# A change to a kernel

A Trainium2 kernel in Tile. Each change is traced through the code before it is run; then its result is given, and at the end why.

## The inputs

From the reference program:

~~~python
kernel_name = 'mk_conv_preact_d4_conv_nchw192_6d5073'
~~~

The reference program's inputs, by name, type and shape:

~~~text
x: float32 [2, 192, 96, 96]
L0_conv_w_reduce: float32 [180, 192]
L0_conv_b_reduce: float32 [180]
L0_conv_w_offset: float32 [360, 180]
L0_conv_b_offset: float32 [360]
L0_conv_w_dcnw: float32 [180, 180, 3, 3]
L0_conv_b_dcnw: float32 [180]
L0_conv_w_dcnh: float32 [180, 180, 3, 3]
L0_conv_b_dcnh: float32 [180]
L0_conv_w_expand: float32 [192, 180]
L0_conv_b_expand: float32 [192]
L0_conv_w_attn: float32 [2, 180]
L0_conv_b_attn: float32 [2]
L1_conv_merge_w: float32 [192, 192, 1, 1]
L1_conv_merge_b: float32 [192]
L2_conv_Wk: float32 [192, 192]
L2_conv_Wv: float32 [192, 192]
L2_conv_Wr: float32 [192, 192]
L2_conv_Wo: float32 [192, 192]
L2_conv_ln_g: float32 [192]
L2_conv_ln_b: float32 [192]
L2_conv_w_decay: float32 [192]
L2_conv_u: float32 [192]
L3_conv_W_in: float32 [768, 192]
L3_conv_conv_w: float32 [384, 1, 4]
L3_conv_conv_b: float32 [384]
L3_conv_W_x: float32 [44, 384]
L3_conv_W_dt: float32 [384, 12]
L3_conv_b_dt: float32 [384]
L3_conv_A_log: float32 [384, 16]
L3_conv_D: float32 [384]
L3_conv_W_out: float32 [192, 384]
~~~

## The kernel

This version passes the check below. Parts that the changes do not touch are left out, as marked.

~~~python
from contextlib import ExitStack
import concourse.bass as bass
from concourse import mybir
from concourse.masks import make_identity
F32 = mybir.dt.float32
I32 = mybir.dt.int32
AF = mybir.ActivationFunctionType
ALU = mybir.AluOpType
AX = mybir.AxisListType
PSUM = bass.MemoryType.PSUM
DRAM = bass.MemoryType.DRAM
B, C, H, W = 2, 192, 96, 96
HW = H * W
P = 128
CH = 96
CM, MH = 180, 90
G, CG, KK = 10, 18, 9
# ... lines 18 to 42 left out
DI, NST, DTR = 384, 16, 12
ND = DI // P
# ... lines 45 to 48 left out
class Net:
# ... lines 50 to 67 left out
    def gn(self, layer, b, stats):
# ... lines 69 to 71 left out
        with tc.tile_pool(name=f"gn{layer}{b}", bufs=1) as sm, tc.tile_pool(
            name=f"gnp{layer}{b}", bufs=1, space=PSUM
        ) as ps:
# ... lines 75 to 82 left out
            nc.vector.tensor_tensor(d, mv[:, :, 0], mean, ALU.subtract)
# ... lines 84 to 97 left out
    def stats_of(self, src, b, stats):
        nc, tc = self.nc, self.tc
        with tc.tile_pool(name=f"st{b}", bufs=4 - 2 * b) as sb:
# ... lines 101 to 109 left out
    def layer0(self, x, out):
        nc, tc, ins = self.nc, self.tc, self.ins
        new = [self.new_stats(1, b) for b in range(B)]
        with ExitStack() as ctx:
            wp = ctx.enter_context(tc.tile_pool(name="w0", bufs=1))
# ... lines 115 to 125 left out
            with tc.tile_pool(name="wn0", bufs=1) as wn:
# ... lines 127 to 130 left out
                with tc.tile_pool(name="wb0", bufs=1) as wb:
                    wall, bias = self.reduce_constants(wb, xp_d, o_d)
                    with tc.tile_pool(name="r0", bufs=4) as sb, tc.tile_pool(
# ... lines 134 to 148 left out
                    with tc.tile_pool(name="r1", bufs=2) as sb:
# ... lines 150 to 155 left out
                with tc.tile_pool(name="m0", bufs=1) as sm:
# ... lines 157 to 174 left out
            with tc.tile_pool(name="e0", bufs=3) as sb, tc.tile_pool(
                name="e0s", bufs=1
            ) as sm, tc.tile_pool(name="e0p", bufs=5, space=PSUM) as ps, tc.tile_pool(
# ... lines 178 to 199 left out
    def reduce_constants(self, wn, xp_d, o_d):
# ... lines 201 to 203 left out
        with tc.tile_pool(name="wr0", bufs=1) as wr, tc.tile_pool(
# ... lines 205 to 340 left out
    def near_constants(self, wn, at_d):
# ... lines 342 to 344 left out
        with tc.tile_pool(name="pl0", bufs=1) as tmp:
# ... lines 346 to 365 left out
            for kind, (rows, columns) in enumerate(TILES):
# ... lines 367 to 371 left out
                for a, (v, n) in enumerate(((row, rows), (column, columns))):
# ... lines 373 to 377 left out
                    nc.vector.tensor_tensor(inner[:, a : a + 1], v, first, ALU.subtract)
# ... lines 379 to 400 left out
            for kind, (t0, n) in enumerate(((0, nt), (nt, 3), (nt + 3, 4))):
                for a in range(2):
                    nc.vector.tensor_tensor(
                        where[:, t0 : t0 + n, 2 * a : 2 * a + 2],
                        at[:, kind, 2 * a : 2 * a + 2].unsqueeze(1).to_broadcast([P, n, 2]),
                        corner[:, a, t0 : t0 + n].unsqueeze(2).to_broadcast([P, n, 2]),
# ... lines 407 to 464 left out
    def near0(self, b, xp_d, o_d, u_d, f_d, sums, far, top, con, aside):
        nc, tc = self.nc, self.tc
        with ExitStack() as ctx:
            sb = ctx.enter_context(tc.tile_pool(name=f"n0{b}", bufs=2))
            s1 = ctx.enter_context(tc.tile_pool(name=f"n0s{b}", bufs=1))
# ... lines 470 to 474 left out
            tot = s1.tile([P, NO, STRIPS + 1], F32, name="tot")
            lst = s1.tile([P, NT, 8], F32, name="lst")
            origin = FRAME - REACH
            def positions(kind, tile, y0, x0):
# ... lines 479 to 503 left out
                away = s1.tile([P, 2, NS], F32, name="away")
                nc.scalar.activation(away, u, AF.Abs, bias=con["mid"])
                yield
                out = s1.tile([P, NS], F32, name="out")
# ... lines 508 to 513 left out
            def hats(u, l, ng):
# ... lines 515 to 517 left out
                nc.gpsimd.tensor_tensor(
# ... lines 519 to 521 left out
                    ALU.subtract,
# ... lines 523 to 550 left out
            def turn(sp):
                n = 2 * KK
                st = ss.tile([P, n, LT], F32, name="st")
                for i, q0 in enumerate(range(0, n, 4)):
# ... lines 555 to 564 left out
                    else:
                        nc.scalar.copy(st[:, q0 : q0 + m], pt[:, :m])
# ... lines 567 to 571 left out
            def sample(sts, xw, l, kind, parts, patches, vals):
# ... lines 573 to 582 left out
                for i in range(min(4, len(patches))):
# ... lines 584 to 612 left out
                    for e in range(2):
                        to = outs[e][: nh * 64]
                        if kind == 2:
                            to = to[:, :, vr : vr + together * nr]
                            to = to.rearrange("p s (j r) c -> p j s (r c)", j=together)
                            nc.scalar.copy(
# ... lines 619 to 624 left out
                        wide = together * ncol
                        nc.scalar.copy(
                            to[:, :, vr : vr + nr, vc : vc + wide],
                            pvs[e][: nh * 64, : together * w].rearrange(
                                "p (s r c) -> p s r c", r=nr, c=wide
                            ),
                        )
            def gathered(main, more, n, l, vals, parts):
# ... lines 633 to 645 left out
                if l < 2:
# ... lines 647 to 663 left out
                    wide, groups = 2 * size, [(0, [to[0], to[0]], 32 * 2 * size)]
                else:
# ... lines 666 to 671 left out
                    wide, groups = size, [
# ... lines 673 to 676 left out
                for cv in range(2):
                    for high in range(2):
# ... lines 679 to 684 left out
                        for lane, starts, apart in groups:
                            lane += 64 * high
                            nc.sync.dma_start(
                                out=more[lane : lane + CG, :, slot * third : slot * third + w],
                                in_=bass.AP(
                                    to.tensor,
                                    starts[cv].offset + s0,
                                    [[wide, CG], [apart, nh], [1, w]],
# ... lines 693 to 783 left out
            fa = s1.tile([P, 3, 10, W + 4], F32, name="fa")
            nc.gpsimd.memset(fa, 0.0)
            ed = s1.tile([P, 3, H + 4, 4], F32, name="ed")
            roles = [
                [
                    s1.tile([P, (2 if l < 2 else 1) * KK * HW1], F32, name=f"val{l}{e}")
# ... lines 790 to 793 left out
            mores = [s1.tile([P, 2 * KK * HW1], F32, name=f"more{i}") for i in range(2)]
# ... lines 795 to 855 left out
            xws, us, hs, sps = {}, {}, {}, []
# ... lines 857 to 859 left out
            def hatted(k):
                n, l = stages[k]
                return hats(us[n], l, 1 + (l < 2))
# ... lines 863 to 870 left out
            for n in range(2):
                us[n] = next(wheres[n])
# ... lines 873 to 897 left out
            for k, (n, l) in enumerate(stages):
# ... lines 899 to 945 left out
                if l == 1:
                    us[n + 2] = next(where, None)
# ... lines 948 to 953 left out
            total = s1.tile([P, NO], F32, name="total")
# ... lines 955 to 965 left out
            more = s1.tile([P, 2], F32, name="more")
# ... lines 967 to 980 left out
            m1 = s1.tile([P, 1], F32, name="m1")
# ... lines 982 to 984 left out
            m2 = s1.tile([1, 1], F32, name="m2")
# ... lines 986 to 990 left out
            none = s1.tile([P, 1], F32, name="none")
            nc.vector.tensor_scalar(none, pm[:, 0:1], -1.0, 1.0, ALU.mult, ALU.add)
            nc.vector.tensor_scalar(top, top, none, None, ALU.mult)
    def far0(self, b, xp_d, o_d, f_d, sums_d):
        nc, tc, ins = self.nc, self.tc, self.ins
        S = G * KK
        with ExitStack() as ctx:
            wp = ctx.enter_context(tc.tile_pool(name=f"w0f{b}", bufs=1))
# ... lines 999 to 1039 left out
            with tc.For_i(0, HW // P, 1) as ti:
# ... lines 1041 to 1074 left out
                nc.vector.tensor_tensor(lof, lof, over, ALU.subtract)
                d = sb.tile([P, 2, 2, NS], F32, name="d")
                nc.vector.tensor_tensor(
                    d[:, :, 1], pos.rearrange("p (a s) -> p a s", a=2), lo, ALU.subtract
# ... lines 1079 to 1094 left out
                for cv in range(2):
# ... lines 1096 to 1117 left out
                    for i0 in range(0, KCH, 4):
# ... lines 1119 to 1126 left out
                        nc.scalar.copy(vT[:c, i0 : i0 + n, :], pt[:c, :n, :])
# ... lines 1128 to 1161 left out
    def missed0(self, top, at_d, u_d, xp_d, sm, found):
# ... lines 1163 to 1187 left out
        def floor(x):
            lo = new(x.shape[2:])
            nc.vector.tensor_copy(lo, whole(x))
            return both(lo, both(lo, x, ALU.is_gt), ALU.subtract)
# ... lines 1192 to 1266 left out
        part = [None, both(pos, low, ALU.subtract)]
# ... lines 1268 to 1279 left out
        for a, k in enumerate((ky, kx)):
            nc.vector.scalar_tensor_tensor(
                out[:, :, a], where[:, :, 2 * a], 1.0, k, ALU.add, ALU.subtract
# ... lines 1283 to 1315 left out
            got = sm.tile([P, 4, CW], F32, name="got")
# ... lines 1317 to 1358 left out
    def prepare0(self, b, sums, found, wex, wat, bat, sm, pa, parts):
# ... lines 1360 to 1395 left out
        nc.vector.tensor_scalar(lg, lg, top, None, ALU.subtract)
# ... lines 1397 to 1404 left out
        nc.vector.tensor_tensor(top, at[:, 0:1], at[:, 1:2], ALU.subtract)
# ... lines 1406 to 1426 left out
        T = 512
# ... lines 1428 to 1482 left out
    def layer1(self, x, out, stats):
        nc, tc = self.nc, self.tc
        R = 16
        T = R * W
        new = [self.new_stats(2, b) for b in range(B)]
        gns = [self.gn(1, b, stats[b]) for b in range(B)]
        with tc.tile_pool(name="w1", bufs=1) as wp, tc.tile_pool(
            name="l1", bufs=2
        ) as sb, tc.tile_pool(name="l1p", bufs=4, space=PSUM) as ps:
            wm = self.load_halves("w_merge", C, wp)
            bm = self.load("b_merge", [CH, 2], pool=wp)
            for b in range(B):
                for r in range(0, H, R):
# ... lines 1496 to 1511 left out
                    for k in range(2):
# ... lines 1513 to 1523 left out
                        nc.vector.scalar_tensor_tensor(
# ... lines 1525 to 1529 left out
                            ALU.subtract,
                        )
                        nc.vector.tensor_tensor(t[:, k], t[:, k], pair[:, 1:, 1:], ALU.subtract)
# ... lines 1533 to 1562 left out
    def layer2(self, x, out, stats):
        nc, tc, ins = self.nc, self.tc, self.ins
        T = 512
# ... lines 1566 to 1570 left out
        with ExitStack() as ctx:
            wp = ctx.enter_context(tc.tile_pool(name="w2", bufs=1))
            sb = ctx.enter_context(tc.tile_pool(name="l2", bufs=2))
            s3 = ctx.enter_context(tc.tile_pool(name="l2s", bufs=3))
            s4 = ctx.enter_context(tc.tile_pool(name="l2t", bufs=4))
            s1 = ctx.enter_context(tc.tile_pool(name="l2o", bufs=1))
# ... lines 1577 to 1743 left out
            def carry(i):
# ... lines 1745 to 1747 left out
                if (back, g) in last:
                    nc.scalar.copy(opq[:, :, first], last[back, g][:, :, end])
# ... lines 1750 to 1754 left out
            def top(i):
# ... lines 1756 to 1767 left out
                nc.vector.tensor_tensor(z, k, opq[:, 0, was], ALU.subtract)
# ... lines 1769 to 1789 left out
            def sums(i):
# ... lines 1791 to 1801 left out
                if seq[i][0]:
                    nd = s3.tile([P, 2, T], F32, name="nd")
# ... lines 1804 to 1830 left out
            def logged(i):
                nd = got[i]["nd"]
                r0 = pr.tile([P, T], F32, name="r0")
                nc.scalar.activation(r0, nd[:, 1], AF.Ln)
# ... lines 1835 to 1839 left out
            def scaled(i):
                back, c, g = seq[i]
                nd, r0 = got[i]["nd"], got[i]["r0"]
                if g == 0:
                    chunks[c] = s3.tile([P, 3, T], F32, name="h")
# ... lines 1845 to 1851 left out
            def tail(c):
                h = chunks[c]
                sq = s1.tile([P, 3, T], F32, name="sq")
# ... lines 1855 to 1872 left out
                rs = s1.tile([P, T], F32, name="rs")
                nc.scalar.activation(rs, pt, AF.Ln, bias=self.eps)
# ... lines 1875 to 1945 left out
            for i in range(n + 3):
# ... lines 1947 to 1976 left out
                if back(i - 1) and seq[i - 1][2] == 2:
                    put = spread
                    spread = [tail(seq[i - 1][1])]
# ... lines 1980 to 1983 left out
    def layer3(self, x, out, stats):
        nc, tc, ins = self.nc, self.tc, self.ins
        TM = 511
        short = HW % TM + TM
        whole = [TM] * (HW // TM - 1)
# ... lines 1989 to 1991 left out
        NQ = ND * NV
        gns = [self.gn(3, b, stats[b]) for b in range(B)]
        with ExitStack() as ctx:
            wp = ctx.enter_context(tc.tile_pool(name="w3", bufs=1))
            s1 = ctx.enter_context(tc.tile_pool(name="l3s", bufs=1))
            sb = ctx.enter_context(tc.tile_pool(name="l3", bufs=2))
            s3 = ctx.enter_context(tc.tile_pool(name="l3h", bufs=3))
# ... lines 1999 to 2001 left out
            cw = self.load("conv_w", [P, ND, 4], pool=wp)
            cb = self.load("conv_b", [P, ND], pool=wp)
            wx = wp.tile([P, ND, NBC + DTR], F32, name="wx")
# ... lines 2005 to 2015 left out
            b2 = self.load("b_dt", [P, ND], pool=wp)
            nc.vector.tensor_tensor(b2, b2, b2, ALU.add)
            alog = self.load("A_log", [P, ND, NST], pool=wp)
            dsk = self.load("D", [P, ND], pool=wp)
            w_out = self.load("w_out", [P, ND, C], ins["w_out"].rearrange("(d p) o -> p d o", p=P), wp)
# ... lines 2021 to 2027 left out
                    spread[:, v],
                    same[:, 8 * v : 8 * v + 8].unsqueeze(1).to_broadcast([P, NST, 8]),
                )
            gather = wp.tile([P, NV, 32], F32, name="gather")
            nc.vector.memset(gather, 0.0)
            for v in range(NV):
                nc.vector.tensor_reduce(
                    gather[:, v, 8 * v : 8 * v + 8],
                    self.ident.rearrange("p (n e) -> p e n", e=8),
                    axis=AX.X,
                    op=ALU.add,
                )
            own = wp.tile([P, NST], F32, name="own")
            nc.vector.tensor_reduce(
                own, self.ident.rearrange("p (n e) -> p n e", e=8), axis=AX.X, op=ALU.add
            )
            nA = wp.tile([P, ND, NV, 4], F32, name="nA")
            with tc.tile_pool(name="l3z", bufs=1, space=PSUM) as pz:
                for r in range(4):
                    at = slice(32 * r, 32 * r + 32)
                    pt = pz.tile([P, NV, ND, NST], F32, name=f"pz{r}")
                    for v in range(NV):
                        nc.tensor.matmul(
                            pt[:, v],
                            spread[at, v].rearrange("p n e -> p (n e)"),
                            alog[at],
                            start=True,
                            stop=True,
                            tile_position=(32 * r, 0),
                        )
                    one = wp.tile([P, NV, ND, NST], F32, name="one")
                    nc.vector.tensor_tensor(
                        one.rearrange("p v i n -> p (v i) n"),
                        pt.rearrange("p v i n -> p (v i) n"),
                        own.unsqueeze(1).to_broadcast([P, NV * ND, NST]),
                        ALU.mult,
                    )
                    nc.vector.tensor_reduce(
                        nA[:, :, :, r].rearrange("p i v -> p v i"), one, axis=AX.X, op=ALU.add
                    )
            nA = nA.rearrange("p i v r -> p (i v r)")
            nc.scalar.activation(nA, nA, AF.Exp)
            nc.vector.tensor_scalar(nA, nA, -1.0, None, ALU.mult)
            ps = ctx.enter_context(tc.tile_pool(name="l3p", bufs=1, space=PSUM))
            taps = wp.tile([P, ND, 4, P], F32, name="taps")
            skip = wp.tile([P, ND, P], F32, name="skip")
            for d in range(ND):
                for j in range(4):
                    nc.vector.tensor_scalar(
                        taps[:, d, j], self.ident, cw[:, d, j : j + 1], None, ALU.mult
                    )
                nc.vector.tensor_scalar(skip[:, d], self.ident, dsk[:, d : d + 1], None, ALU.mult)
            state = wp.tile([P, NQ, 4], F32, name="state")
            tail = wp.tile([P, ND, 3], F32, name="tail")
            none = wp.tile([P, 4], F32, name="none")
            nc.vector.memset(none, 0.0)
            decays = [ps.tile([P, TM + 1], F32, name=f"da{j}") for j in range(5)]
            for da in decays:
                nc.vector.memset(da[:, :1], 0.0)
            ctx.enter_context(
                tc.manual_schedule(
                    engines={
                        mybir.EngineType.PE,
                        mybir.EngineType.Activation,
                        mybir.EngineType.DVE,
                        mybir.EngineType.Pool,
                    }
                )
            )
            steps = []
            for b in range(B):
                t0 = 0
                for T in halved + whole if b == 0 else whole + halved:
                    steps.append((b, t0, T))
                    t0 += T
            ns = len(steps)
            got = {}
            spare = [da[:, 1:] for da in decays]
            def bank(T):
                if spare:
# ... lines 2108 to 2130 stand in the diff
                    for k in range(2):
                        nc.tensor.matmul(
                            pe, w_in[:, k, at : at + P], xn[:, k], start=k == 0, stop=k == 1
                        )
                    return pe
                for d in range(ND):
                    pe = project(d * P)
                    yield
                    nc.scalar.copy(xi[:, d, 3:], pe)
                    if d == ND - 1:
                        nc.scalar.copy(tail, xi[:, :, T : T + 3])
                    yield
                for d in range(ND):
                    pe = project(DI + d * P)
                    yield
                    nc.scalar.copy(zs[:, d], pe)
                    yield
                for d in range(ND):
                    pe = bank(T)
                    for j in range(4):
                        nc.tensor.matmul(
                            pe, taps[:, d, j], xi[:, d, j : j + T], start=j == 0, stop=j == 3
                        )
                    yield
                    nc.scalar.activation(us[:, d], pe, AF.Identity, bias=cb[:, d : d + 1])
                    yield
                nc.scalar.activation(zs, zs, AF.Silu)
                nc.scalar.activation(us, us, AF.Silu)
                yield
            def late(s):
                us = got[s]["us"]
                T = steps[s][2]
                xd = sb.tile([NBC + DTR, TM], F32, name="xd")[:, :T]
                pe = bank(T)
                for d in range(ND):
                    nc.tensor.matmul(
                        pe[: NBC + DTR], wx[:, d], us[:, d], start=d == 0, stop=d == ND - 1
                    )
                yield
                nc.scalar.copy(xd, pe[: NBC + DTR])
                br = dr.tile([NBC * TM], F32, name="br")[: NBC * T].rearrange("(n t) -> n t", t=T)
                nc.sync.dma_start(out=br, in_=xd[:NBC])
                rows = []
                for name, at in (("cs", 0), ("bs", NST)):
                    t = sb.tile([P, TM], F32, name=name)[:, :T]
                    one = br[at : at + NST]
                    nc.sync.dma_start(
                        out=t,
                        in_=bass.AP(one.tensor, one.offset, [[T, NST], [0, 8], [1, T]]),
                    )
                    rows.append(t)
                dl = sb.tile([P, ND, TM], F32, name="dl")[:, :, :T]
                du = s1.tile([P, ND, TM], F32, name="du")[:, :, :T]
                ud = dr.tile([ND * P * TM], F32, name="ud")[: ND * P * T]
                ud = ud.rearrange("(i v e r t) -> i v e r t", i=ND, v=NV, e=8, r=4)
                got[s].update(xd=xd, cs=rows[0], bs=rows[1], dl=dl, ud=ud)
                ln = s1.tile([P, ND, TM], F32, name="ln")[:, :, :T]
                yield
                for d in range(ND):
                    pe = bank(T)
                    nc.tensor.matmul(
                        pe, wdt[:, d * P : (d + 1) * P], xd, start=True, stop=True
                    )
                    yield
                    nc.scalar.activation(du[:, d], pe, AF.Abs, bias=b2[:, d : d + 1])
                    nc.scalar.activation(dl[:, d], pe, AF.Relu, bias=b2[:, d : d + 1])
                    yield
# ... lines 2198 to 2207 stand in the diff
                nc.gpsimd.tensor_tensor(du, dl, us, ALU.mult)
                for r in range(4):
                    nc.sync.dma_start(
                        out=ud[:, :, :, r].rearrange("i v e t -> (v e) i t"),
                        in_=du[32 * r : 32 * r + 32],
                    )
                yield
            def where(k):
                return k // NQ, k % NQ, k % NQ // NV, k % NV
            def load(k):
                s, q, i, v = where(k)
                T = steps[s][2]
                t = sc.tile([P, 4, TM + 1], F32, name="bu")[:, :, : T + 1]
                one = got[s]["ud"][i, v]
                nc.sync.dma_start(
                    out=t[:, :, 1:],
                    in_=bass.AP(one.tensor, one.offset, [[0, NST], [4 * T, 8], [1, 4 * T]]),
                )
                nc.scalar.copy(t[:, :, 0], none if steps[s][1] == 0 else state[:, q])
                got[s]["bu", q] = t
            def times_b(k):
                s, q, _, _ = where(k)
                bu = got[s]["bu", q][:, :, 1:]
                nc.gpsimd.tensor_tensor(
                    bu, bu, got[s]["bs"].unsqueeze(1).to_broadcast([P, 4, steps[s][2]]), ALU.mult
                )
            def steps_of(k):
                s, q, i, v = where(k)
                T = steps[s][2]
                das = [decays[(4 * k + r) % 5][:, : T + 1] for r in range(4)]
                for r in range(4):
                    at = slice(32 * r, 32 * r + 32)
                    nc.tensor.matmul(
                        das[r][:, 1:],
                        spread[at, v].rearrange("p n e -> p (n e)"),
                        got[s]["dl"][at, i],
                        start=True,
                        stop=True,
                        tile_position=(32 * r, 0),
                    )
                got[s]["da", q] = das
            def decay(k):
                s, q, _, _ = where(k)
                for r in range(4):
                    da = got[s]["da", q][r][:, 1:]
                    nc.scalar.activation(
                        da, da, AF.Exp, scale=nA[:, 4 * q + r : 4 * q + r + 1]
                    )
            def scan(k):
                s, q, _, _ = where(k)
                h = s3.tile([P, 4, TM + 1], F32, name="h")[:, :, : steps[s][2] + 1]
                bu = got[s]["bu", q]
                for r in range(4):
                    nc.vector.tensor_tensor_scan(
                        h[:, r], got[s]["da", q][r], bu[:, r], 0.0, ALU.mult, ALU.add
                    )
                got[s]["h", q] = h
            def keep(k):
                s, q, _, _ = where(k)
                nc.scalar.copy(state[:, q], got[s]["h", q][:, :, steps[s][2]])
            def rows_c(s):
                cc = ps.tile([P, TM], F32, name="cc")[:, : steps[s][2]]
                nc.tensor.matmul(
                    cc,
                    pick.rearrange("p n e -> p (n e)"),
                    got[s]["xd"][:NST],
                    start=True,
                    stop=True,
                )
                got[s]["cc"] = cc
            def times_c(k):
                s, q, _, _ = where(k)
                T = steps[s][2]
                hc = s3.tile([P, 3, TM], F32, name="hc")[:, :, :T]
                nc.vector.tensor_tensor(
                    hc,
                    got[s]["h", q][:, :3, 1:],
                    got[s]["cc"].unsqueeze(1).to_broadcast([P, 3, T]),
                    ALU.mult,
                )
                got[s]["hc", q] = hc
            def times_c_aside(k):
                s, q, _, _ = where(k)
                hp = s3.tile([P, TM], F32, name="hp")[:, : steps[s][2]]
                nc.gpsimd.tensor_tensor(hp, got[s]["h", q][:, 3, 1:], got[s]["cs"], ALU.mult)
                got[s]["hp", q] = hp
            def sum_of(k):
                s, q, i, v = where(k)
                if v == 0:
                    acc = ps.tile([P, TM], F32, name="acc")[:, : steps[s][2]]
                    nc.tensor.matmul(
                        acc, skip[:, i], got[s]["us"][:, i], start=True, stop=False
                    )
                    got[s]["acc"] = acc
                acc = got[s]["acc"]
                for r in range(4):
                    nc.tensor.matmul(
                        acc[32 * r : 32 * r + 32],
                        gather[:, v],
                        got[s]["hc", q][:, r] if r < 3 else got[s]["hp", q],
                        start=False,
                        stop=v == NV - 1,
                        tile_position=(0, 32 * r),
                    )
            def gate(k):
                s, q, i, v = where(k)
                if i == 0:
                    got[s]["y"] = s1.tile([P, ND, TM], F32, name="y")[:, :, : steps[s][2]]
                nc.vector.tensor_tensor(
                    got[s]["y"][:, i], got[s]["acc"], got[s]["zs"][:, i], ALU.mult
                )
            def output(s):
                b, t0, T = steps[s]
                y = got[s]["y"]
                xr = s1.tile([CH, 2, TM], F32, name="xr")[:, :, :T]
                nc.sync.dma_start(out=xr, in_=halves(x[b])[:, :, t0 : t0 + T])
                for m in range(2):
                    pe = bank(T)
                    for d in range(ND):
                        nc.tensor.matmul(
                            pe[:CH],
                            w_out[:, d, m * CH : (m + 1) * CH],
                            y[:, d],
                            start=d == 0,
                            stop=d == ND - 1,
                        )
                    yield
                    nc.vector.tensor_tensor(xr[:, m], pe[:CH], xr[:, m], ALU.add)
                    if m == 1:
                        nc.sync.dma_start(out=halves(out[b])[:, :, t0 : t0 + T], in_=xr)
                    yield
            for s, make in ((0, early), (0, late), (1, early)):
                if s < ns:
                    for _ in make(s):
                        pass
            spare.clear()
            nk = ns * NQ
            for k in range(3):
                load(k)
            for k in range(2):
                times_b(k)
            rows_c(0)
            steps_of(0)
            decay(0)
            AHEAD = {1: "late", 7: "early", 8: "early", 9: "early"}
            BEHIND = {
                0: "late",
                1: "late",
                2: "late",
                3: "out",
                4: "out",
                5: "early",
                6: "early",
                7: "early",
                8: "early",
                9: "early",
                10: "early",
            }
            running = {"out": iter(()), "late": iter(()), "early": iter(())}
            def go(name):
                next(running[name], None)
            for k in range(nk):
                s, q, _, _ = where(k)
                if q == 0 and s + 1 < ns:
                    running["late"] = late(s + 1)
                if q == 2 and s:
                    running["out"] = output(s - 1)
                if q == 3 and s + 2 < ns:
                    running["early"] = early(s + 2)
                if q in AHEAD:
                    go(AHEAD[q])
                    go(AHEAD[q])
                if k >= 2:
                    sum_of(k - 2)
# ... lines 2382 to 2387 stand in the diff
                    steps_of(k + 1)
                if q in BEHIND:
                    go(BEHIND[q])
                if k + 1 < nk:
                    decay(k + 1)
                if q in BEHIND and BEHIND[q] != "out":
                    go(BEHIND[q])
# ... lines 2395 to 2406 stand in the diff
                if k + 2 < nk:
                    times_b(k + 2)
                if k + 3 < nk:
                    load(k + 3)
                keep(k)
            sum_of(nk - 2)
            times_c_aside(nk - 1)
            sum_of(nk - 1)
            gate(nk - 1)
            for _ in output(ns - 1):
                pass
def network(tc, ins, out):
    with ExitStack() as ctx:
        net = Net(tc, ctx, ins)
        x = ins["x"]
        xs = [net.dram.tile([B, C, HW], F32, name=f"x{i}_d") for i in range(1, 4)]
        stats = net.layer0(x, xs[0])
        stats = net.layer1(xs[0], xs[1], stats)
        stats = net.layer2(xs[1], xs[2], stats)
        net.layer3(xs[2], out, stats)
def arrays_of(inputs):
    import numpy as np
    a = {k: np.asarray(v) for k, v in inputs.items()}
    l0, l1, l2, l3 = ({k[8:]: v for k, v in a.items() if k.startswith(f"L{i}_conv_")} for i in range(4))
    def col(v, n):
        return v.reshape(-1, n).T
    off = (2, G, KK, 2)
    place = np.arange(HW).reshape(-1, P).T
    tap = np.arange(2 * G * KK) % KK
    got = {
        "x": a["x"].reshape(B, C, HW),
        "w_red": l0["w_reduce"].T,
        "b_red": col(l0["b_reduce"], MH),
        "b_red_row": l0["b_reduce"],
        "w_off": l0["w_offset"].reshape(*off, CM).transpose(4, 3, 0, 1, 2).reshape(CM, 2 * NS),
        "b_off": l0["b_offset"].reshape(off).transpose(3, 0, 1, 2).reshape(2 * NS),
        "w_dcn": np.stack(
            [
                v.reshape(CM, G, CG, KK).transpose(1, 3, 2, 0).reshape(G * KK * CG, CM)
                for v in (l0["w_dcnw"], l0["w_dcnh"])
            ]
        ),
        "b_dcn": np.stack([col(l0["b_dcnw"], MH), col(l0["b_dcnh"], MH)], axis=1),
        "w_exp": l0["w_expand"].T,
        "b_exp": col(l0["b_expand"], CH),
        "w_attn": l0["w_attn"].T,
        "b_attn": l0["b_attn"],
        "w_merge": l1["merge_w"][:, :, 0, 0].T,
        "b_merge": col(l1["merge_b"], CH),
        "w_k": l2["Wk"].T,
        "w_v": l2["Wv"].T,
        "w_r": l2["Wr"].T,
        "w_o": l2["Wo"].T,
        "ln_g": col(l2["ln_g"], CH),
        "ln_b": col(l2["ln_b"], CH),
        "w_decay": col(l2["w_decay"], CH),
        "u": col(l2["u"], CH),
        "w_in": l3["W_in"].T,
        "conv_w": l3["conv_w"].reshape(ND, P, 4).transpose(1, 0, 2),
        "conv_b": col(l3["conv_b"], P),
        "w_x": l3["W_x"].T,
        "w_dt": l3["W_dt"].T,
        "b_dt": col(l3["b_dt"], P),
        "A_log": l3["A_log"].reshape(ND, P, NST).transpose(1, 0, 2),
        "D": col(l3["D"], P),
        "w_out": l3["W_out"].T,
        "c_gmat": np.kron(np.eye(16), np.full((6, 6), 1 / 6)).astype(np.float32),
        "c_taps": np.concatenate([tap // 3, tap % 3]).astype(np.float32),
        "c_groups": (np.arange(2 * G * KK) // KK % G).astype(np.float32),
        "c_place": np.stack([place // W, place % W], axis=1).astype(np.float32),
    }
    return {k: np.ascontiguousarray(v) for k, v in got.items()}
def kernel(**inputs):
    import numpy as np
    import concourse.bacc as bacc
    import concourse.tile as tile
    from concourse.bass_utils import run_bass_kernel_spmd
    nc = bacc.Bacc("TRN2", target_bir_lowering=False, num_devices=1)
    arrays = {f"in_{k}": v for k, v in arrays_of(inputs).items()}
    ins = {
        k[3:]: nc.dram_tensor(k, v.shape, mybir.dt.from_np(v.dtype), kind="ExternalInput").ap()
        for k, v in arrays.items()
    }
    out = nc.dram_tensor("out_0", (B, C, HW), mybir.dt.from_np(np.dtype("float32")), kind="ExternalOutput").ap()
    with tile.TileContext(nc) as tc:
# ... lines 2492 to 2494 left out
~~~

## The check

Each version is built for the chip and then run in the instruction-level simulator with its race detector on. The run must end, and the outputs must be finite and agree with the reference within bounds. A version can fail by a data race, a semaphore race, a deadlock, NaN or inf, wrong values, a read of memory that it has not written, or a refusal by the build. The simulator fills memory that was never written with NaN and refuses most reads of bytes that still belong to an earlier tile. Tile gives a tile its slot at its first write; tiles of one tag take their slots in the order in which the code first writes them, while other ready work may be reordered; a deadlock over slots is found when the kernel is built.

## Change 1, to the kernel above

~~~diff
--- before.py
+++ after.py
@@ -2108,23 +2108,27 @@
                     spare.append(spare.pop(0))
                     return spare[-1][:, :T]
                 return ps.tile([P, TM], F32, name="pe")[:, :T]
+            def conv_in():
+                return s1.tile([P, ND, TM + 3], F32, name="xi")
             def early(s):
                 b, t0, T = steps[s]
                 xt = s1.tile([CH, 2, TM], F32, name="xt")[:, :, :T]
                 nc.sync.dma_start(out=xt, in_=halves(x[b])[:, :, t0 : t0 + T])
+                us = s3.tile([P, ND, TM], F32, name="us")[:, :, :T]
+                zs = s3.tile([P, ND, TM], F32, name="zs")[:, :, :T]
+                wide = conv_in()
+                xi = wide[:, :, : T + 3]
+                got[s] = {"us": us, "zs": zs, "wide": wide}
+                if t0 == 0:
+                    nc.gpsimd.memset(tail, 0.0)
+                nc.scalar.copy(xi[:, :, 0:3], tail)
+                yield
                 xn = s1.tile([CH, 2, TM], F32, name="xn")[:, :, :T]
                 gs, gb = gns[b]
                 for k in range(2):
                     nc.scalar.activation(
                         xn[:, k], xt[:, k], AF.Identity, bias=gb[:, k : k + 1], scale=gs[:, k : k + 1]
                     )
-                us = s3.tile([P, ND, TM], F32, name="us")[:, :, :T]
-                zs = s3.tile([P, ND, TM], F32, name="zs")[:, :, :T]
-                xi = s1.tile([P, ND, TM + 3], F32, name="xi")[:, :, : T + 3]
-                got[s] = {"us": us, "zs": zs}
-                if t0 == 0:
-                    nc.gpsimd.memset(tail, 0.0)
-                nc.scalar.copy(xi[:, :, 0:3], tail)
                 yield
                 def project(at):
                     pe = bank(T)
@@ -2198,10 +2202,13 @@
                 nc.scalar.activation(du, du, AF.Exp, scale=-1.0)
                 nc.scalar.activation(ln, du, AF.Identity, bias=1.0)
                 yield
+                wide = got[s + 1]["wide"] if s + 1 in got else conv_in()
+                lw = wide[:, :, 3 : T + 3]
+                nc.scalar.activation(lw, ln, AF.Ln)
+                yield
                 nc.vector.scalar_tensor_tensor(du, ln, -1.0, du, ALU.add, ALU.subtract)
-                nc.scalar.activation(ln, ln, AF.Ln)
                 yield
-                nc.gpsimd.tensor_tensor(ln, ln, du, ALU.subtract)
+                nc.gpsimd.tensor_tensor(ln, lw, du, ALU.subtract)
                 yield
                 nc.gpsimd.tensor_tensor(dl, dl, ln, ALU.add)
                 yield
@@ -2382,6 +2389,8 @@
                 if q == 0 and s:
                     rows_c(s)
                 scan(k)
+                if q == 4:
+                    go("late")
                 if q in (4, 5):
                     go("out")
                 if k + 1 < nk:
@@ -2395,12 +2404,13 @@
                 if q == 3:
                     go("late")
                     go("early")
+                    go("late")
                 times_c(k)
                 if k >= 2 and (k - 2) % NV == NV - 1:
                     gate(k - 2)
-                if q in (4, 5, 6, 7):
+                if q in (5, 6, 7):
                     go("late")
-                if q == 11:
+                if q in (4, 11):
                     go("early")
                 if k:
                     times_c_aside(k - 1)
~~~

### Trace

1. The diff, hunk by hunk.
   - `conv_in()` is the one place that makes tag `xi` in `s1` (one slot, [P, 3, TM+3] F32).
   - `early` moves the `us`, `zs` and `xi` tiles and the tail copy ahead of `xn`, adds a `yield`, and stores `"wide"` in `got[s]`.
   - `late` writes Ln into `lw = wide[:, :, 3 : T + 3]`, a view of an `xi` tile, with a new `yield` behind it. The Pool subtract reads `lw`.
   - The main loop adds `go("late")` at q 4 after `scan`, and adds one at q 3.
   - At the end of a trip, q 4 leaves the late list and joins the early one.

2. Sizes. `spread` and `gather` use `8 * v` within 32 rows, and `ud` is split as v, e=8, r=4 over P=128, so NV=4. ND=3, so NQ=12. The slot size of `xi` is unchanged and no tag is added, so space does not grow.

3. Stages of the new `early`, one per `next`:
   - E1 is the `xt` load and the tail copy.
   - E2 is `xn`.
   - E3 is the d=0 matmul and E4 is `nc.scalar.copy(xi[:, d, 3:], pe)` for d=0. E5 and E6 serve d=1, E7 and E8 serve d=2 with the tail.
   - E9 to E14 are `zs`, E15 to E20 the convolution, E21 Silu.

4. Stages of the new `late`:
   - L1 is the `wx` matmuls and L2 the `xd` copy with its DMAs.
   - L3 to L8 are three matmul and Abs/Relu pairs.
   - L9 is Exp and `bias=1.0`.
   - L10 is `nc.scalar.activation(lw, ln, AF.Ln)`.
   - L11 is the `scalar_tensor_tensor` into `du`.
   - L12 is `nc.gpsimd.tensor_tensor(ln, lw, du, ALU.subtract)`.
   - L13 is `dl + ln`, L14 is `du = dl * us` with the stores.

5. Does the prologue share a tile wrongly? `early(0)` runs whole, then `late(0)`. `got[1]` does not exist, so `conv_in()` gives a fresh tile, used by L10 and L12 before `early(1)` makes its own. This order is sound, and the reads of `lw` find bytes that L10 wrote.

6. First main trip group, s=0, with `late(1)` and `early(2)`.
   - q 0: BEHIND gives L1, `decay`, L2.
   - q 1: AHEAD gives L3, L4; BEHIND gives L5, L6.
   - q 2: L7, L8.
   - q 3: BEHIND is "out". Then `go("late")` is L9, `go("early")` is E1, and the added `go("late")` is L10. At L10 `got[2]` exists, so `lw` is columns 3 onward of the tile that `early(2)` will convolve.
   - q 4: after `scan`, L11. At the end, `if q in (4, 11)` gives E2.
   - q 5: BEHIND is "early", so E3, `decay`, E4. Only after `times_c(k)` does `if q in (5, 6, 7)` give L12.

7. Does E4 precede the read of `lw`? E4 stands at the second BEHIND call of q 5, and L12 stands below it in the same trip. E4 writes `xi[:, 0, 3:]`, the very bytes of `lw[:, 0]`. The listing order is therefore Ln write, projection write, Pool read.

8. Could Tile restore the old contents? Both names are views of one tile. Tile adds a wait so that the Pool read follows E4, as the code order says. That removes a race, and it makes L12 take the projection instead of the logarithm for d=0, on every schedule. Slices d=1 and d=2 are written by E6 and E8 in q 6 and q 7 or later, so they are read intact at q 5.

9. Does the opposite corruption occur? L10 at q 3 comes before E4, so the projection that the convolution reads is not overwritten. Columns 0 to 2 hold the tail copy and `lw` starts at 3. The convolution input survives.

10. A middle group, any s with s+2 < ns, repeats step 6 unchanged, since `out` does not alter the counts. In the last two groups no `early(s+2)` is made. `late(ns-1)` then finds `got[ns]` absent and takes a fresh tile, which is sound. So steps 1 to ns-2 are all damaged.

11. Does the added `early` stage still finish? From q 3: E1; q 4 E2; q 5 E3, E4; q 6 E5, E6; q 7 AHEAD E7, E8 and BEHIND E9, E10; q 8 E11 to E14; q 9 E15 to E18; q 10 E19, E20; q 11 E21. All 21 stages run. `late` ends with L12 to L14 at q 5, 6, 7, so its 14 stages run too. No work is dropped.

12. Slot deadlock: the new `xi` tile is first written at E1 in q 3, after `early(s+1)` did its convolution in the previous group. The previous holder has no later reader, so this closes.

13. What does the bad slice become? `dl` for i=0 becomes Relu(x) plus a projection minus `du`. By L11 `du` is only the rounding rest of 1 + e. The true addition, the log of 1 + exp(-|x|), is never negative. The projection of normalised data takes both signs, so `dl` goes negative in many places.

14. Where does it go? `decay` computes `AF.Exp` with `scale=nA`, where `nA` is minus an exponential, hence negative. A negative `dl` gives a factor above one. `tensor_tensor_scan` multiplies the state by that factor along up to 511 columns, and `keep` carries the state to the next step over 9216 positions. The sum of exponents is no longer bounded above; a long run past about 88 exceeds fp32. An infinity there meets `times_c` and the sums and turns into NaN.

15. Does something hold it down? Only a clearly positive x in `Relu` would keep `dl` above zero. The values of `b_dt` and `A_log` are not printed, so overflow is likely rather than certain, while the wrong slice is certain.

16. Legality: Ln reads and writes SBUF on ScalarE. The Pool operands are all SBUF, as the PSUM page of the Trainium skill demands of GpSimd. No refusal is found.

17. Forecast: the overwrite in q 5 breaks `dl` for the first channel block in nearly every step, with all accesses ordered. The damaged decay should grow without bound in the scan, so non-finite values are the likeliest first sign, with finite wrong values as the alternative.

Verdict before the run: it produces NaN or inf (chance of passing: 3 in 100).

### Result

The version produced NaN or inf.

~~~text
NonfiniteError: dt.float32@da3_86865_set+1:[[512, 128], [1, 264]]_acted has 15154 nonfinite elements, 44.84493371212121%
~~~

## Trying a fix

Step 7 found it: E4 overwrites `lw[:, 0]` before L12 reads it. The 15154 nonfinite elements lie in a 264-column `Exp` output in bank `da3`, past column 0, fed by the damaged `dl`. L12 must precede E4; moving one call keeps the other stages in place.

~~~diff
--- before.py
+++ after.py
@@ -2390,5 +2390,5 @@
                     rows_c(s)
                 scan(k)
-                if q == 4:
+                if q in (4, 5):
                     go("late")
                 if q in (4, 5):
@@ -2409,5 +2409,5 @@
                 if k >= 2 and (k - 2) % NV == NV - 1:
                     gate(k - 2)
-                if q in (5, 6, 7):
+                if q in (6, 7):
                     go("late")
                 if q in (4, 11):
~~~

L11 stays at q 4, L12 now follows `scan` at q 5, and E3 and E4 come after it, so Pool reads the logarithm in all three slices. L13 and L14 stay at q 6 and q 7, giving 14 stages still. No tile or `pe` use moves. E4 must wait for Pool, but L12 depends only on earlier work, so no cycle is seen. A second hidden fault is the remaining risk, and a small one. Chance of passing: 91 in 100.

The patched version passed the check.

The run confirms the order of L12 before E4 and shows no second fault on the test's inputs; the patched version was not run on a chip. The patch cures the fault and keeps the whole change. The d=0 copy on ScalarE now waits for the Pool subtract. By the same issue order, L12 at the end of trip q 4, after L11, would also come before E4.

## Why change 1 failed

Tile keeps overlapping accesses to one tile, of which at least one is a write, in the order in which the code issues them. Where it adds a wait, it makes them safe from races, but it does not know which value a read was meant to get. Before the change Ln ran in place in `ln`, a tile that `early` never writes, so no order of the two generators could harm it. A chip would compute the same wrong `dl`: harm (not run).

The trace in hindsight. Steps 6 to 8 decided it. The stage counts hold: 21 for `early`, 14 for `late`, and damaged steps 1 to ns-2.

The forecast misplaces the growth: "The damaged decay should grow without bound in the scan". The nonfinite elements are in the output of `decay`, which the scan only reads, so single exponentials had already left the finite range; the running product of step 14 was not needed.

Step 15 called overflow likely, and nonfinite values did occur on the test's inputs. The size of the projection stayed a guess, as the input values are not printed. The patched version passed, which agrees with steps 9, 11 and 12 finding no second fault.

To carry over. When a scratch value is parked in a tile that another generator fills, list the stages of both in issue order. Check, slice by slice, that the scratch lives on the shared bytes, from its write to its last read, either wholly before the owner's first write of them or wholly after the owner's last read of them.
